# A change to a kernel

A Trainium2 kernel in raw Bass. Each change is traced through the code before it is run; then its result is given, and at the end why.

## The inputs

From the reference program:

~~~python
kernel_name = 'mk_gps_d1_gnn_r8_761aa2'
~~~

The reference program's inputs, by name, type and shape:

~~~text
x: float32 [1250, 512]
src: int32 [20000]
dst: int32 [20000]
L0_gnn_W_self: float32 [512, 512]
L0_gnn_W_neigh: float32 [512, 512]
L0_gnn_b: float32 [512]
L0_mix_Wq: float32 [512, 512]
L0_mix_bq: float32 [512]
L0_mix_Wk: float32 [512, 512]
L0_mix_bk: float32 [512]
L0_mix_Wv: float32 [512, 512]
L0_mix_bv: float32 [512]
L0_mix_Wo: float32 [512, 512]
L0_mix_bo: float32 [512]
L0_mix_bn_scale: float32 [512]
L0_mix_bn_bias: float32 [512]
L0_mix_bn_mean: float32 [512]
L0_mix_bn_var: float32 [512]
L0_ffn_Wq: float32 [512, 512]
L0_ffn_bq: float32 [512]
L0_ffn_Wk: float32 [512, 512]
L0_ffn_bk: float32 [512]
L0_ffn_Wv: float32 [512, 512]
L0_ffn_bv: float32 [512]
L0_ffn_Wo: float32 [512, 512]
L0_ffn_bo: float32 [512]
L0_ffn_g1: float32 [512]
L0_ffn_beta1: float32 [512]
L0_ffn_g2: float32 [512]
L0_ffn_beta2: float32 [512]
L0_ffn_Wg: float32 [512, 8]
L0_ffn_bg: float32 [8]
L0_ffn_W1: float32 [8, 512, 256]
L0_ffn_b1: float32 [8, 256]
L0_ffn_W2: float32 [8, 256, 512]
L0_ffn_b2: float32 [8, 512]
~~~

## The kernel

This version passes the check below. Parts that the changes do not touch are left out, as marked.

~~~python
import concourse.bass as bass
from concourse import mybir
from contextlib import ExitStack
F32 = mybir.dt.float32
F32R = mybir.dt.float32r
BF16 = mybir.dt.bfloat16
F16 = mybir.dt.float16
I32 = mybir.dt.int32
U32 = mybir.dt.uint32
ALU = mybir.AluOpType
ACT = mybir.ActivationFunctionType
AX = mybir.AxisListType
N, D, E = 1250, 512, 20000
P = 128
T = -(-N // P)
NP = T * P
KC = D // P
PIECES = [(0, 512), (512, 1024), (1024, NP)]
COUNT_PIECES = [(0, 512), (512, 1024), (1024, NP + 2)]
CE = 125
# ... lines 21 to 26 stand in the diff
BIG = 10000.0
def rows(t):
    return min(P, N - t * P)
def cols(t):
    return slice(t * P, t * P + rows(t))
def gps_layer(nc, x, src, dst, w_all, mix_bq, mix_bv, mix_rows, ffn_bq, ffn_bk, ffn_rows,
              wg, bg, b1, b2, out):
    ctx = ExitStack()
    with ctx:
# ... lines 36 to 38 left out
        def place(name, shape, dt, offset):
            return nc.alloc_sbuf_tensor_at(name, shape, dt, offset=offset)
        def region(size):
            o = at[0]
# ... lines 43 to 49 stand in the diff
                n *= s
# ... lines 51 to 57 stand in the diff
        rows_b = place("rows_b", [P, T, D], F32, r_b)
        mask = place("mask", [P, NE, NP], BF16, r_b)
        w_h = place("w_h", [P, 2, KC, D], F32R, r_w)
        w_l = place("w_l", [P, 2, KC, D], F32R, r_w + 16384)
        stage = place("stage", [P, KC, D], F32, r_stage)
        acc = place("acc", [P, T, D], F32, r_acc)
        prob = place("prob", [P, 2, NP], F32, r_p)
        adj_h = place("adj_h", [P, NP], F32R, r_p)
        adj_l = place("adj_l", [P, NP], F32R, r_p + 5120)
        tmp = place("tmp", [P, 2, NP], F32, r_p)
        row_c = place("row_c", [P, 6, D], F32, r_rows)
# ... lines 69 to 75 left out
        iota16 = place("iota16", [P, NP], F16, o); o += 2560
        bv_rep_h = place("bv_rep_h", [P, KC, P], F32R, o); o += 2048
        bv_rep_l = place("bv_rep_l", [P, KC, P], F32R, o); o += 2048
        edge_i = place("edge_i", [CP, 4, CE], I32, o)
# ... lines 80 to 88 stand in the diff
        ident = small("ident", [P, P], F32)
        ones = small("ones", [P, P], F32)
        zero16 = small("zero16", [P, D], BF16)
        edge_t = small("edge_t", [CE, 2, CH + 1], F32)
# ... lines 93 to 96 left out
        rs = small("rs", [P, T], F32)
        nr = small("nr", [P, T], F32)
        rdeg = small("rdeg", [P, T], F32)
        z_mix = small("z_mix", [P, T], F32)
# ... lines 101 to 109 stand in the diff
        tile_lo = small("tile_lo", [T, 2], F32)
        span = small("span", [T, 4], F32)
        span_i = small("span_i", [T, 2], I32)
        diag = place("diag", [CP, 4, CP], F32, r_w)
# ... lines 114 to 116 left out
        wg_h = place("wg_h", [P, KC, P], F32R, r_b + 20480)
        wg_l = place("wg_l", [P, KC, P], F32R, r_b + 22528)
        wg_f = place("wg_f", [P, KC, P], F32, r_b + 24576)
        lg_t = place("lg_t", [NE, NP], F32, r_b + 26624)
        oh_t = place("oh_t", [NE, NP], F32R, r_b + 31744)
        b2_f = place("b2_f", [NE, D], F32, r_over + 26048)
        sel = place("sel", [NE, NE, P], F32R, r_b + 36864)
        b2_h = place("b2_h", [NE, D], F32R, r_over + 24000)
        b2_l = place("b2_l", [NE, D], F32R, r_over + 20480)
        lg = place("lg", [P, T, NE], F32, r_over + 22528)
        m8 = place("m8", [P, T, 8], F32, r_over + 22848)
        ix = place("ix", [P, T, 8], U32, r_over + 23168)
# ... lines 129 to 140 stand in the diff
            return ctx.enter_context(nc.semaphore(name))
        filled = {s: sem("filled_" + s) for s in slot}
        drained = {s: sem("drained_" + s) for s in slot}
        jobs, used = {}, {s: 0 for s in slot}
        def book(key, s):
            jobs[key] = (s, used[s])
            used[s] += 1
# ... lines 148 to 169 left out
        for t in range(T):
            book(("o", t), "N%d" % (t % 2))
        for k in range(KC):
            book(("uT", k), "W%d" % (k % 2))
        for t in range(T):
# ... lines 175 to 186 stand in the diff
            book(("tkT", k), "W%d" % (k % 2))
        book("logits", "W0")
        book("lgrows", "N0")
        book("ohT", "W1")
        for e in range(NE):
            book(("mask", e), "W%d" % (e % 2))
        def wait_filled(eng, key):
            s, n = jobs[key]
            eng.wait_ge(filled[s], n + 1)
            return slot[s]
        def wait_drained(eng, key):
            s, n = jobs[key]
            eng.wait_ge(drained[s], n + 1)
# ... lines 200 to 202 left out
        s_stage, s_split, s_scaled = sem("weights_in"), sem("weights_split"), sem("q_weights_scaled")
        s_bq8 = sem("bq_scaled")
        s_setup = sem("setup")
        s_step = sem("vector_step")
        s_ef, s_dg, s_span = sem("edge_floats"), sem("diag_ready"), sem("span_ready")
        s_var, s_sqrt = sem("variance_ready"), sem("sqrt_ready")
        s_rows = sem("normalised_rows")
        s_hi = sem("hi_written")
        s_hot = [sem("onehots_ready%d" % i) for i in range(2)]
        s_hotfree = [sem("onehots_used%d" % i) for i in range(2)]
# ... lines 213 to 223 stand in the diff
        s_gelu, s_hm, s_hh, s_hl = sem("gelu"), sem("hidden_masked"), sem("hidden_hi"), sem("hidden_lo")
        s_hfill = [sem("h_filled%d" % i) for i in range(3)]
        s_y, s_yd, s_hused = sem("y_filled"), sem("y_drained"), sem("hidden_used")
# ... lines 227 to 234 stand in the diff
        STEPS = GROUPS * KC
        R_LN = 2 * KC * (GROUPS - 1) + 2
        HT = NP // 2
        PW = HT // 2
        block = ctx.enter_context(nc.Block())
        @block.sync
        def _(sp):
            sp.dma_start(edge_i[:, 0:2, :], src.rearrange("(j p e) -> p j e", j=2, p=CP)).then_inc(s_edge, 16)
            sp.dma_start(edge_i[:, 2:4, :], dst.rearrange("(j p e) -> p j e", j=2, p=CP)).then_inc(s_edge, 16)
# ... lines 244 to 249 left out
            def unit(u):
                if u:
                    sp.wait_ge(s_split, 2 * u)
                sp.dma_start(stage[:, :, :], w_all[u]).then_inc(s_stage, 16)
            unit(0)
            for i in range(6):
                sp.dma_start(row_c[:, i, :], mix_rows[i:i + 1, :].to_broadcast([P, D])).then_inc(s_rowc, 16)
            for u in range(1, W_Q):
                unit(u)
            sp.wait_ge(s_mixdone, T)
            for i in range(6):
# ... lines 261 to 290 stand in the diff
                sp.wait_ge(s_fin, t + 1)
                sp.dma_start(out[cols(t), :], tok[0:rows(t), t, :]).then_inc(s_out, 16)
            sp.wait_ge(s_out, 16 * T)
        @block.gpsimd
        def _(pool):
            pool.memset(ident[:, :], 0.0).then_inc(s_setup, 1)
            pool.memset(ones[:, :], 1.0).then_inc(s_setup, 1)
            pool.memset(hot_src[:, :, NP:NP + 2], 1.0).then_inc(s_setup, 1)
# ... lines 299 to 312 left out
            for u in range(n_units):
# ... lines 314 to 316 left out
                elif u - 2 in LAST_USE:
                    wait_filled(pool, LAST_USE[u - 2])
                elif u >= 2:
                    n = KC * ((u - 2 - UP) // 2 * 2 + 2)
                    if (u - UP) % 2:
                        pool.wait_ge(s_hused, n)
# ... lines 323 to 328 stand in the diff
                pool.tensor_copy(w_h[:, u % 2], stage[:, :, :]).then_inc(s_split, 1)
# ... lines 330 to 335 stand in the diff
                s, n = jobs[key]
                if n:
                    pe.wait_ge(drained[s], n)
                return slot[s]
            def end(ins, key):
                ins.then_inc(filled[jobs[key][0]], 1)
            def weights(u):
                pe.wait_ge(s_split, 2 * (u + 1))
                return w_h[:, u % 2], w_l[:, u % 2]
            def rows_product(out_ap, ah, al, sl, wh, wl, start=True, stop=True):
                steps = [(a, w, k) for k in range(KC) for a, w in ((ah, wh), (ah, wl), (al, wh))]
                for i, (a, w, k) in enumerate(steps):
                    last = pe.matmul(out_ap, a[:, k, sl], w[:, k, :], start=start and i == 0,
                                     stop=stop and i == len(steps) - 1)
                return last
            def feature_product(out_t, wh, wl, m, ah, al, pieces=PIECES):
                for c0, c1 in pieces:
                    steps = [(a, w, k) for k in range(KC) for a, w in ((ah, wh), (al, wh), (ah, wl))]
                    for i, (a, w, k) in enumerate(steps):
                        last = pe.matmul(out_t[:, c0:c1], w[:, k, m], a[:, k, c0:c1],
                                         start=i == 0, stop=i == len(steps) - 1)
                return last
            def transposes(tag, src_rows, ready):
                for k in range(KC):
                    o_ = begin((tag, k))
                    for t in range(T):
                        if k == 0:
                            ready(t)
                        last = pe.transpose(o_[:, cols(t)], src_rows[0:rows(t), t, k * P:(k + 1) * P],
                                            ident[0:rows(t), 0:rows(t)])
                    end(last, (tag, k))
            def chunk(m):
                return slice(m * P, (m + 1) * P)
# ... lines 369 to 441 left out
            for t in range(T):
                o_ = begin(("score", t))
                for c0, c1 in PIECES:
                    steps = [(a, b, k) for k in range(KC) for a, b in ((0, act_h), (0, act_l), (KC, act_h))]
                    for i, (a, b, k) in enumerate(steps):
                        last = pe.matmul(o_[0:rows(t), c0:c1], big[:, a + k, cols(t)], b[:, k, c0:c1],
                                         start=i == 0, stop=i == len(steps) - 1)
                end(last, ("score", t))
            vh, vl = weights(W_VT)
# ... lines 451 to 457 left out
            for t in range(T):
                last = pe.matmul(o_[0:rows(t), t:t + 1], col_acc[:, cols(t)], ones[:, 0:1], start=True, stop=True)
            end(last, "colsum")
            for m in range(KC):
                wait_drained(pe, ("foldN", m))
            for t in range(T):
                end(rows_product(begin(("o", t))[0:rows(t), :], act_h, act_l, cols(t), fold_h, fold_l), ("o", t))
            transposes("uT", rows_b, lambda t: pe.wait_ge(s_rows, T + t + 1))
            for k in range(KC):
                wait_drained(pe, ("uT", k))
            wh, wl = weights(W_V)
# ... lines 469 to 524 stand in the diff
                wait_drained(pe, ("tkT", k))
            pe.wait_ge(s_route, 2)
            end(feature_product(begin("logits"), wg_h, wg_l, slice(0, P), act_h, act_l), "logits")
            o_ = begin("lgrows")
            wait_drained(pe, "logits")
            for t in range(T):
# ... lines 531 to 542 stand in the diff
                    last = pe.matmul(o_[:, c0:c1], sel[:, e, :], oh_t[:, c0:c1], start=True, stop=True)
                end(last, ("mask", e))
            for s in slot:
                pe.wait_ge(drained[s], used[s])
            def up(n):
                g, j = divmod(n, KC)
                q, half = divmod(g, 2)
                wh, wl = weights(UP + 2 * q)
                for p in range(2):
# ... lines 552 to 554 left out
                    c0 = half * HT + p * PW
                    last = feature_product(hbank[r % 3], wh, wl, chunk(j), act_h[:, :, c0:c0 + PW],
                                           act_l[:, :, c0:c0 + PW], pieces=[(0, PW)])
                    last.then_inc(s_hfill[r % 3], 1)
            def down(n):
                g, j = divmod(n, KC)
                q, half = divmod(g, 2)
                wh, wl = weights(DOWN + 2 * q)
# ... lines 563 to 565 left out
                for i in range(T // 2):
# ... lines 567 to 572 left out
                    for k, (a, w) in enumerate(((hid_h, wh), (hid_h, wl), (hid_l, wh))):
                        last = pe.matmul(o_, a[:, n % 2, sl], w[:, j, :], start=g >= 2 and j == 0 and k == 0,
# ... lines 575 to 585 left out
        def _(act):
# ... lines 587 to 590 left out
                act.activation(rs[:, t0:t1], ve[:, t0:t1], ACT.Sqrt).then_inc(s_sqrt, 1)
            def hi(key, out_ap, in_of, bias=None):
                o_ = wait_filled(act, key)
                if bias is None:
# ... lines 595 to 600 stand in the diff
            for t in range(T):
                hi(("y", t), y_h[0:rows(t), t, :], lambda o_: o_[0:rows(t), :])
            for t in range(T):
                o_ = wait_filled(act, ("hist", t))
# ... lines 605 to 607 left out
                act.activation(counts[:, :], o_[:, 0:NP + 2], ACT.Copy).then_inc(drained["W0"], 1)
# ... lines 609 to 622 left out
            for t in range(T):
# ... lines 624 to 627 left out
                act.activation(prob[0:rows(t), t % 2, 0:N], slot[s][0:rows(t), 0:N], ACT.Exp,
                               bias=nmax[0:rows(t), t:t + 1], accum_out=z_mix[0:rows(t), t:t + 1]) \
                   .then_inc(s_exp, 1)
            for m in range(KC):
                if m == 0:
                    wait_filled(act, ("tT", KC - 1))
                hi(("foldN", m), fold_h[:, m, :], lambda o_: o_[:, :])
            sqrt_of_variance()
            for k in range(KC):
# ... lines 637 to 681 stand in the diff
                o_ = wait_filled(act, ("mask", e))
                act.activation(mask[:, e, :], o_[:, 0:NP], ACT.Copy).then_inc(drained[jobs[("mask", e)][0]], 1)
            hbank = [slot["W1"][:, 1024:1536], slot["N0"], slot["N1"]]
            for r in range(2 * STEPS + 1):
                if r < 2 * STEPS:
# ... lines 687 to 692 left out
                    act.activation(tmp[:, 0, (r % 2) * PW:(r % 2 + 1) * PW], hbank[r % 3][:, 0:PW], ACT.Gelu,
                                   bias=c_b1[:, ft:ft + 1]).then_inc(s_gelu, 1)
# ... lines 695 to 705 left out
        def _(dve):
            chain, his, sq = [0], [0], [0]
            def step(ins):
                ins.then_inc(s_step, 1)
                chain[0] += 1
                dve.wait_ge(s_step, chain[0])
            def lo(key, out_ap, in_of, hi_ap, bias=None):
                o_ = slot[jobs[key][0]]
                his[0] += 1
                dve.wait_ge(s_hi, his[0])
                if bias is None:
                    ins = dve.tensor_tensor(out_ap, in_of(o_), hi_ap.bitcast(F32), ALU.subtract)
                else:
                    ins = dve.scalar_tensor_tensor(out_ap, in_of(o_), bias, hi_ap.bitcast(F32), ALU.add,
                                                   ALU.subtract)
                ins.then_inc(drained[jobs[key][0]], 1)
# ... lines 722 to 858 left out
            def column_sums(t):
# ... lines 860 to 864 left out
                else:
                    ins = dve.scalar_tensor_tensor(col_acc[0:r, 0:N], prob[0:r, t % 2, 0:N], zt[0:r, t:t + 1],
# ... lines 867 to 906 left out
            for t in range(T):
                r = rows(t)
                normalise(rows_b[0:r, t, :], acc[0:r, t, :], t).then_inc(s_rows, 1)
# ... lines 910 to 972 stand in the diff
                step(normalise(own, acc[0:r, t, :], t))
                step(dve.tensor_tensor(own, own, row_c[0:r, 1, :], ALU.add))
                o_ = wait_filled(dve, ("sa", t))
                dve.tensor_tensor(tok[0:r, t, :], o_[0:r, :], own, ALU.add).then_inc(drained[jobs[("sa", t)][0]], 1)
                wait_drained(dve, ("sa", t))
            for t in range(T):
                moments(t, tok[0:rows(t), t, :])
            finish_moments()
# ... lines 981 to 996 stand in the diff
            step(dve.tensor_copy(lg[:, 0:T - 1, :], o_[:, 0:(T - 1) * NE].rearrange("p (t e) -> p t e", e=NE)))
            dve.tensor_copy(lg[0:last_r, T - 1, :], o_[0:last_r, (T - 1) * NE:T * NE]).then_inc(drained["N0"], 1)
            wait_drained(dve, "lgrows")
            for t in range(T):
                r = rows(t)
                step(dve.max(m8[0:r, t, :], lg[0:r, t, :]))
                step(dve.max_index(ix[0:r, t, :], m8[0:r, t, :], lg[0:r, t, :]))
                step(dve.tensor_copy(ixf[0:r, t:t + 1], ix[0:r, t, 0:1]))
                dve.tensor_scalar(oh[0:r, t, :], iota8[0:r, :], ixf[0:r, t:t + 1], None, ALU.is_equal).then_inc(s_route, 1)
# ... lines 1006 to 1017 stand in the diff
                t = half * (T // 2) + i
                r = rows(t)
                dve.tensor_tensor(tok[0:r, t, :], ybank[i][0:r, :], tok[0:r, t, :], ALU.add).then_inc(s_yd, 1)
            def finish_rows(t):
                r = rows(t)
                scaled_norm(tok, t, row_c[0:r, 4, :], acc[0:r, t, :]).then_inc(s_fin, 1)
            ybank = [slot["W0"][:, 0:512], slot["W0"][:, 512:1024], slot["W0"][:, 1024:1536],
                     slot["W1"][:, 0:512], slot["W1"][:, 512:1024]]
            for r in range(2 * STEPS + 1):
                if r < 2 * STEPS:
# ... lines 1028 to 1030 left out
                    c0 = half * HT + (r % 2) * PW
# ... lines 1032 to 1106 left out
~~~

## The check

Each version is built for the chip and then run in the instruction-level simulator with its race detector on. The run must end, and the outputs must be finite and agree with the reference within bounds. A version can fail by a data race, a semaphore race, a deadlock, NaN or inf, wrong values, a read of memory that it has not written, or a refusal by the build. The simulator fills memory that was never written with NaN and refuses most reads of bytes that still belong to an earlier tile.

## Change 1, to the kernel above

~~~diff
--- before.py
+++ after.py
@@ -21,6 +21,7 @@
 CH = E // CE
 CP = CH // 2
 NH, DH = 8, 64
+ZR = 32
 NE, HID = 8, 256
 UNITS = NH * T
 LN_EPS = 1e-5
@@ -43,7 +44,7 @@
             at[0] += -(-size // 32) * 32
             return o
         r_act, r_b, r_w, r_stage = region(40960), region(40960), region(32768), region(8192)
-        r_acc, r_p, r_rows, r_over = region(20480), region(10240), region(12288), region(40960)
+        r_acc, r_rows, r_p, r_over = region(20480), region(12288), region(10240), region(40960)
         def small(name, shape, dt):
             n = 1
             for s in shape[1:]:
@@ -51,7 +52,7 @@
             return place(name, shape, dt, region(n * mybir.dt.size(dt)))
         act_h = place("act_h", [P, KC, NP], F32R, r_act)
         act_l = place("act_l", [P, KC, NP], F32R, r_act + 20480)
-        ctx_rows = place("ctx_rows", [P, T, D], F32, r_act)
+        context_f = place("context_f", [P, KC, NP], F32, r_act + 20480)
         big = place("big", [P, 2 * KC, NP], F32R, r_b)
         y_h = place("y_h", [P, T, D], F32R, r_b)
         y_l = place("y_l", [P, T, D], F32R, r_b + 20480)
@@ -80,9 +81,17 @@
         edge_f = place("edge_f", [CP, 4, CE], F32, o + 2016); o += 4032
         work1 = place("work1", [P, D], F32, o); o += 2048
         assert o <= r_over + 40960
-        val = place("val", [P, T, NH, 3 * DH], BF16, r_over)
-        pt_h = place("pt_h", [P, 2, T, P], F16, r_over + 30720)
-        pt_l = place("pt_l", [P, 2, T, P], F16, r_over + 35840)
+        val_h = place("val_h", [P, T, NH, DH + ZR], F32R, r_p)
+        val_l = place("val_l", [P, T, NH, DH], F32R, r_p + 30720)
+        val_f = place("val_f", [P, T, NH, DH], F32, r_p + 30720)
+        stack_x = place("stack_x", [P, 4, NP], F32R, r_acc)
+        pr = place("pr", [P, 2, NP], F32, r_w)
+        pr_l = place("pr_l", [P, 2, NP], F32R, r_w)
+        pr_h = place("pr_h", [P, 2, NP], F32R, r_w + 10240)
+        piece_max = place("piece_max", [P, T, 3], F32, r_w + 20480)
+        neg_max = place("neg_max", [P, P], F32, r_w + 20608)
+        max_parts = place("max_parts", [P, P], F32, r_w + 21120)
+        tile_mask = place("tile_mask", [P, T], F32, r_w + 21632)
         tok = place("tok", [P, T, D], F32, r_over)
         hid_h = place("hid_h", [P, 2, 640], F32R, r_over + 30720)
         hid_l = place("hid_l", [P, 2, 640], F32R, r_over + 35840)
@@ -101,9 +110,6 @@
         nmax = small("nmax", [P, T], F32)
         cfac = small("cfac", [P, T], F32)
         zt = small("zt", [P, T], F32)
-        nm = small("nm", [P, 2], F32)
-        zz = small("zz", [P, 2], F32)
-        rz = small("rz", [P, 2], F32)
         cols_c = small("cols_c", [P, 4 * KC + 16 + 1], F32)
         bq_pair = small("bq_pair", [P, KC, 2], F32R)
         bt = small("bt", [P, KC], F32)
@@ -129,12 +135,12 @@
         ixf = place("ixf", [P, T], F32, r_over + 23488)
         oh = place("oh", [P, T, NE], F32, r_over + 23552)
         iota8 = small("iota8", [P, NE], F32)
-        cten = place("cten", [P, DH], F32, region(256))
         assert at[0] <= nc.sbuf_usable_end, (at[0], nc.sbuf_usable_end)
         c_mbq, c_mbv = cols_c[:, 0:KC], cols_c[:, KC:2 * KC]
         c_fbq, c_fbk = cols_c[:, 2 * KC:3 * KC], cols_c[:, 3 * KC:4 * KC]
         c_b1, c_bg = cols_c[:, 4 * KC:4 * KC + 16], cols_c[0:NE, 4 * KC + 16:4 * KC + 17]
         qk_dram = nc.dram_tensor("qk_dram", [2, NH, 2, DH, NP], F32, kind="Internal").ap()
+        x1_dram = nc.dram_tensor("x1_dram", [N, D], F32, kind="Internal").ap()
         slot = {s: ctx.enter_context(nc.psum_tensor(s, [P, 512 * n], F32))[:, :]
                 for s, n in (("W0", 3), ("W1", 3), ("N0", 1), ("N1", 1))}
         def sem(name):
@@ -175,12 +181,26 @@
             book(("v", t), "N%d" % (t % 2))
         for i in range(2 * KC):
             book(("qk", i), "W%d" % (i % 2))
+        pieces_no = [0]
+        def book_narrow(key):
+            book(key, "N%d" % (pieces_no[0] % 2))
+            pieces_no[0] += 1
+        def max_tiles(i):
+            h, t = divmod(i, T)
+            return [(h + 1, a) for a in ([0, 1] if t == 0 else [t + 1] if t < T - 1 else []) if h + 1 < NH]
+        def book_maxima(h, t):
+            for c in range(len(PIECES)):
+                book_narrow(("max", h, t, c))
+            if t == T - 1:
+                book_narrow(("turn", h))
+        for t in range(T):
+            book_maxima(0, t)
         for i in range(UNITS):
-            book(("S", i), "W0")
-            book(("PT", i), "W1")
-            book(("AV", i), "N%d" % (i % 2))
-        for k in range(KC):
-            book(("cT", k), "W%d" % (k % 2))
+            book(("ST", i), "W0")
+            for h, t in max_tiles(i):
+                book_maxima(h, t)
+        for h in range(NH):
+            book(("AV", h), "W1")
         for t in range(T):
             book(("sa", t), "N%d" % (t % 2))
         for k in range(KC):
@@ -213,11 +233,14 @@
         s_deg = sem("degrees_read")
         s_max, s_exp, s_pfree = sem("mix_max"), sem("mix_exp"), sem("mix_prob_used")
         s_bqp, s_bvr = sem("bq_pair_ready"), sem("bv_rep_ready")
-        s_v32, s_v1, s_v2r, s_v2, s_v3 = (sem("v_sum"), sem("v_part1"), sem("v_rest"), sem("v_part2"),
-                                          sem("v_part3"))
+        s_vh, s_vl, s_vpad = sem("v_hi"), sem("v_lo"), sem("v_blocks")
         s_store = [sem("qk_store%d" % i) for i in range(4)]
-        s_stack = [sem("stack_in%d" % i) for i in range(2)]
-        s_amax, s_aexp, s_aptr = sem("att_max"), sem("att_exp"), sem("att_prob_hi")
+        s_stack = [sem("stack_in%d" % i) for i in range(3)]
+        s_amax = sem("maxima_found")
+        s_clear, s_shift, s_ppad = sem("stack_cleared"), sem("maxima_in_stack"), sem("prob_pads")
+        s_phi, s_plo, s_av = sem("prob_hi"), sem("prob_lo"), sem("prob_used")
+        s_ctx, s_chi, s_clo = sem("context_ready"), sem("context_hi"), sem("context_lo")
+        s_spill, s_x1 = sem("x1_stored"), sem("x1_back")
         s_pads, s_mixdone = sem("pads_zeroed"), sem("mix_rows_done")
         s_tok, s_route = sem("tokens_ready"), sem("router_step")
         s_wg, s_b2 = sem("router_weights_in"), sem("b2_in")
@@ -227,8 +250,14 @@
         s_fin, s_out = sem("row_final"), sem("out_stored")
         W_NEIGH, W_SELF, W_QT, W_KT, W_VT, W_MO, W_V, W_Q, W_K, W_O = range(10)
         LAST_USE = {W_NEIGH: ("y", T - 1), W_SELF: ("self", T - 1), W_QT: ("foldM", KC - 1), W_KT: "bt",
-                    W_VT: ("foldN", KC - 1), W_MO: "bvo", W_V: ("v", T - 1), W_Q: ("qk", KC - 1),
-                    W_K: ("qk", 2 * KC - 1), W_O: ("sa", T - 1)}
+                    W_VT: ("foldN", KC - 1), W_MO: "bvo", W_V: ("v", T - 1),
+                    W_O: ("sa", T - 1)}
+        QK = [(0, 0), (0, 1), (1, 0), (1, 1), (0, 2), (0, 3), (1, 2), (1, 3)]
+        LAST_USE[W_Q], LAST_USE[W_K] = ("qk", 5), ("qk", 7)
+        Q1, Q2, K1, K2 = range(4)
+        def stack(h):
+            b = (h + 2) % 3
+            return stack_x if b == 2 else big[:, 4 * b:4 * b + 4, :]
         UP, DOWN = 10, 11
         GROUPS = NE // 2 * 2
         n_units = UP + NE
@@ -261,30 +290,42 @@
                 sp.dma_start(row_c[:, i, :], ffn_rows[i:i + 1, :].to_broadcast([P, D])).then_inc(s_ffnrow, 16)
             for u in (W_Q, W_K):
                 unit(u)
-            for i in range(2 * KC):
+            for t in range(T):
+                sp.dma_start(x1_dram[cols(t), :], acc[0:rows(t), t, :]).then_inc(s_spill, 16)
+            def load_stack(h):
+                b, st = (h + 2) % 3, stack(h)
+                sp.dma_start(st[:, Q1, :].bitcast(F32), qk_dram[0, h].rearrange("a d n -> (a d) n")).then_inc(s_stack[b], 16)
+                for dst_, which, part in ((st[0:DH, Q2, :], 0, 0), (st[0:DH, K1, :], 1, 0),
+                                          (st[DH:P, K1, :], 1, 0), (st[0:DH, K2, :], 1, 1)):
+                    sp.dma_start(dst_.bitcast(F32), qk_dram[which, h, part]).then_inc(s_stack[b], 16)
+            for i, (which, k) in enumerate(QK):
                 wait_drained(sp, ("qk", i))
                 for part in range(2):
                     for hh in range(2):
-                        sp.dma_start(qk_dram[i // KC, 2 * (i % KC) + hh, part],
+                        sp.dma_start(qk_dram[which, 2 * k + hh, part],
                                      big[hh * DH:(hh + 1) * DH, part * KC + i % KC, :].bitcast(F32)) \
                           .then_inc(s_store[i % 4], 16)
+                if i == 3:
+                    sp.wait_ge(s_store[0], 64)
+                    sp.wait_ge(s_store[2], 64)
+                    sp.wait_ge(s_spill, 16 * T)
+                    sp.wait_ge(s_rows, 2 * T)
+                    load_stack(0)
             for i in range(4):
                 sp.wait_ge(s_store[i], 2 * 64)
-            for h in range(NH):
-                if h >= 2:
-                    wait_filled(sp, ("S", (h - 1) * T - 1))
-                b = 3 * (h % 2)
-                sp.dma_start(big[:, b, :].bitcast(F32), qk_dram[0, h].rearrange("a d n -> (a d) n")).then_inc(s_stack[h % 2], 16)
-                for part in range(2):
-                    for rep in range(2):
-                        sp.dma_start(big[rep * DH:(rep + 1) * DH, b + 1 + part, :].bitcast(F32), qk_dram[1, h, part]) \
-                          .then_inc(s_stack[h % 2], 16)
             unit(W_O)
+            for h in range(1, NH):
+                if h >= 3:
+                    wait_filled(sp, ("ST", (h - 2) * T - 1))
+                load_stack(h)
+            wait_filled(sp, ("ST", 6 * T - 1))
+            for t in range(T):
+                sp.dma_start(acc[0:rows(t), t, :], x1_dram[cols(t), :]).then_inc(s_x1, 16)
+            sp.wait_ge(s_pads, 1)
+            sp.dma_start(wg_f[:, :, 0:NE], wg).then_inc(s_wg, 16)
+            wait_filled(sp, ("AV", NH - 1))
+            sp.dma_start(b2_f[:, :], b2).then_inc(s_b2, 16)
             unit(UP)
-            wait_filled(sp, ("sa", T - 1))
-            sp.wait_ge(s_pads, 3)
-            sp.dma_start(wg_f[:, :, 0:NE], wg).then_inc(s_wg, 16)
-            sp.dma_start(b2_f[:, :], b2).then_inc(s_b2, 16)
             for u in range(DOWN, n_units):
                 unit(u)
             for t in range(T):
@@ -323,6 +364,8 @@
                     else:
                         r = 2 * n - 1
                         pool.wait_ge(s_hfill[r % 3], r // 3 + 1)
+                if u in (W_O, UP):
+                    wait_filled(pool, ("AV", NH - 1))
                 if u == W_Q:
                     pool.tensor_scalar(stage[:, :, :], stage[:, :, :], DH ** -0.5, None, ALU.mult).then_inc(s_scaled, 1)
                     pool.wait_ge(s_scaled, 1)
@@ -330,6 +373,20 @@
                 pool.wait_ge(s_split, 2 * u + 1)
                 pool.tensor_tensor(w_l[:, u % 2], stage[:, :, :], w_h[:, u % 2].bitcast(F32), ALU.subtract) \
                     .then_inc(s_split, 1)
+                if u == W_K:
+                    pool.wait_ge(s_split, 2 * (u + 1))
+                    for h in range(NH):
+                        if h == 0:
+                            pool.wait_ge(s_spill, 16 * T)
+                            pool.wait_ge(s_rows, 2 * T)
+                        elif h < 3:
+                            for i in range(4):
+                                pool.wait_ge(s_store[i], 2 * 64)
+                        else:
+                            wait_filled(pool, ("ST", (h - 2) * T - 1))
+                        for c, (a, v) in enumerate(((Q2, 0.0), (K2, 1.0))):
+                            pool.memset(stack(h)[DH:P, a, :].bitcast(F32), v).then_inc(s_clear, 1)
+                            pool.wait_ge(s_clear, 2 * h + c + 1)
         @block.tensor
         def _(pe):
             def begin(key):
@@ -469,56 +526,69 @@
             for t in range(T):
                 end(rows_product(begin(("v", t))[0:rows(t), :], act_h, act_l, cols(t), wh, wl), ("v", t))
             for i in range(2 * KC):
-                wh, wl = weights(W_Q + i // KC)
-                end(feature_product(begin(("qk", i)), wh, wl, chunk(i % KC), act_h, act_l), ("qk", i))
-            def scores(i):
+                which, k = QK[i]
+                wh, wl = weights(W_Q + which)
+                end(feature_product(begin(("qk", i)), wh, wl, chunk(k), act_h, act_l), ("qk", i))
+            def maxima(h, t):
+                st = stack(h)
+                if t == 0:
+                    pe.wait_ge(s_stack[(h + 2) % 3], 80 * (h // 3 + 1))
+                    pe.wait_ge(s_clear, 2 * h + 2)
+                for c, (c0, c1) in enumerate(PIECES):
+                    o_ = begin(("max", h, t, c))
+                    pe.matmul(o_[0:rows(t), 0:c1 - c0], st[:, Q1, cols(t)], st[:, K1, c0:c1], start=True, stop=False)
+                    end(pe.matmul(o_[0:rows(t), 0:c1 - c0], st[:, Q2, cols(t)], st[:, K2, c0:c1], start=False,
+                                  stop=True), ("max", h, t, c))
+                if t == T - 1:
+                    o_ = begin(("turn", h))
+                    pe.wait_ge(s_amax, h + 1)
+                    end(pe.transpose(o_[:, 0:P], neg_max[:, :], ident[:, :]), ("turn", h))
+            def shifted_scores(i):
                 h, t = divmod(i, T)
+                st = stack(h)
                 if t == 0:
-                    pe.wait_ge(s_stack[h % 2], 80 * (h // 2 + 1))
-                o_ = begin(("S", i))
-                b = 3 * (h % 2)
+                    pe.wait_ge(s_shift, h + 1)
+                o_ = begin(("ST", i))
                 for c0, c1 in PIECES:
-                    for part in range(2):
-                        last = pe.matmul(o_[0:rows(t), c0:c1], big[:, b, cols(t)], big[:, b + 1 + part, c0:c1],
-                                         start=part == 0, stop=part == 1)
-                end(last, ("S", i))
-            def turn(i):
-                t = i % T
-                pe.wait_ge(s_aexp, i + 1)
-                o_ = begin(("PT", i))
-                for kt in range(T):
-                    last = pe.transpose(o_[:, kt * P:kt * P + rows(t)], prob[0:rows(t), i % 2, chunk(kt)],
-                                        ident[0:rows(t), 0:rows(t)])
-                end(last, ("PT", i))
+                    pe.matmul(o_[0:rows(t), c0:c1], st[:, K1, cols(t)], st[:, Q1, c0:c1], start=True, stop=False)
+                    last = pe.matmul(o_[0:rows(t), c0:c1], st[:, K2, cols(t)], st[:, Q2, c0:c1], start=False, stop=True)
+                end(last, ("ST", i))
             def values(i):
                 h, t = divmod(i, T)
-                wait_drained(pe, ("PT", i))
+                r = rows(t)
+                if t == 0:
+                    begin(("AV", h))
                 if i == 0:
-                    pe.wait_ge(s_v3, T)
-                o_ = begin(("AV", i))
-                for kt in range(T):
-                    r = rows(kt)
-                    pe.matmul(o_[0:rows(t), 0:3 * DH], pt_h[0:r, i % 2, kt, 0:rows(t)], val[0:r, kt, h, :],
-                              start=kt == 0, stop=False, skip_group_check=True)
-                    last = pe.matmul(o_[0:rows(t), 0:2 * DH], pt_l[0:r, i % 2, kt, 0:rows(t)],
-                                     val[0:r, kt, h, 0:2 * DH], start=False, stop=kt == T - 1,
-                                     skip_group_check=True)
-                end(last, ("AV", i))
-            for i in range(UNITS + 2):
+                    pe.wait_ge(s_vl, T)
+                    pe.wait_ge(s_vpad, 1)
+                    pe.wait_ge(s_ppad, 2)
+                o_ = slot["W1"]
+                pe.wait_ge(s_phi, i + 1)
+                for a, b in ((val_h, pr_h), (val_l, pr_h), (val_h, pr_l)):
+                    if b is pr_l:
+                        pe.wait_ge(s_plo, i + 1)
+                    for c0, c1 in PIECES:
+                        last = pe.matmul(o_[0:DH if a is val_l else DH + ZR, c0:c1], a[0:r, t, h, :],
+                                         b[0:r, i % 2, c0:c1],
+                                         start=t == 0 and a is val_h and b is pr_h,
+                                         stop=t == T - 1 and b is pr_l)
+                if t == T - 1:
+                    end(last, ("AV", h))
+                else:
+                    last.then_inc(s_av, 1)
+            for t in range(T):
+                maxima(0, t)
+            for i in range(UNITS + 1):
                 if i < UNITS:
-                    scores(i)
-                if i >= 2:
-                    values(i - 2)
-                if 1 <= i <= UNITS:
-                    turn(i - 1)
-            wait_drained(pe, ("AV", UNITS - 2))
-            wait_drained(pe, ("AV", UNITS - 1))
-            transposes("cT", ctx_rows, lambda t: None)
-            for k in range(KC):
-                wait_drained(pe, ("cT", k))
+                    shifted_scores(i)
+                    for h, t in max_tiles(i):
+                        maxima(h, t)
+                if i:
+                    values(i - 1)
+            pe.wait_ge(s_clo, NH)
             wh, wl = weights(W_O)
             for t in range(T):
-                end(rows_product(begin(("sa", t))[0:rows(t), :], big[:, 0:KC], big[:, KC:2 * KC], cols(t), wh, wl),
+                end(rows_product(begin(("sa", t))[0:rows(t), :], act_h, act_l, cols(t), wh, wl),
                     ("sa", t))
             transposes("tkT", tok, lambda t: pe.wait_ge(s_tok, t + 1))
             for k in range(KC):
@@ -531,12 +601,11 @@
                 last = pe.transpose(o_[0:rows(t), t * NE:(t + 1) * NE], lg_t[:, cols(t)], ident[0:NE, 0:NE])
             end(last, "lgrows")
             o_ = begin("ohT")
-            pe.wait_ge(s_route, 2 + T)
+            pe.wait_ge(s_route, 4 + NE + T)
             for t in range(T):
                 last = pe.transpose(o_[0:NE, cols(t)], oh[0:rows(t), t, :], ident[0:rows(t), 0:rows(t)])
             end(last, "ohT")
             wait_drained(pe, "ohT")
-            pe.wait_ge(s_route, 2 + T + NE + 2)
             for e in range(NE):
                 o_ = begin(("mask", e))
                 for c0, c1 in PIECES:
@@ -595,6 +664,11 @@
                     act.activation(out_ap, in_of(o_), ACT.Copy).then_inc(s_hi, 1)
                 else:
                     act.activation(out_ap, in_of(o_), ACT.Identity, bias=bias).then_inc(s_hi, 1)
+            def context_hi(h):
+                p0 = h % 2 * DH
+                act.wait_ge(s_ctx, h + 1)
+                act.activation(act_h[p0:p0 + DH, h // 2, 0:N], context_f[p0:p0 + DH, h // 2, 0:N], ACT.Copy) \
+                   .then_inc(s_chi, 1)
             sqrt_of_variance()
             for k in range(KC):
                 hi(("xT", k), act_h[:, k, 0:N], lambda o_: o_[:, 0:N])
@@ -637,45 +711,34 @@
                 hi(("uT", k), act_h[:, k, 0:N], lambda o_: o_[:, 0:N])
             for t in range(T):
                 r = rows(t)
-                v = tmp[0:r, t % 2, 0:D].rearrange("p (h d) -> p h d", h=NH)
-                act.wait_ge(s_v32, t + 1)
-                act.activation(val[0:r, t, :, 0:DH], v, ACT.Copy).then_inc(s_v1, 1)
-                act.wait_ge(s_v2r, t + 1)
-                act.activation(val[0:r, t, :, DH:2 * DH], v, ACT.Copy).then_inc(s_v2, 1)
-            for i in range(2 * KC):
-                c = cols_c[:, 2 * KC + i:2 * KC + i + 1]
+                wait_drained(act, ("v", t))
+                if t == 0:
+                    wait_filled(act, ("o", T - 1))
+                act.activation(val_h[0:r, t, :, 0:DH], val_f[0:r, t, :, :], ACT.Copy) \
+                   .then_inc(s_vh, 1)
+            for i, (which, k) in enumerate(QK):
+                c = cols_c[:, 2 * KC + which * KC + k:2 * KC + which * KC + k + 1]
                 if i >= 4:
                     act.wait_ge(s_store[i % 4], 64)
                 if i == 0:
-                    wait_drained(act, ("uT", KC - 1))
                     act.wait_ge(s_bq8, 1)
                 hi(("qk", i), big[:, i % KC, :], lambda o_: o_[:, 0:NP], bias=c)
-            for i in range(UNITS + 1):
-                if i < UNITS:
-                    r = rows(i % T)
-                    act.wait_ge(s_amax, i + 1)
-                    if i == 0:
-                        act.wait_ge(s_pads, 1)
-                    if i >= 2:
-                        wait_filled(act, ("PT", i - 2))
-                        wait_drained(act, ("AV", i - 2))
-                    act.activation(prob[0:r, i % 2, 0:N], slot["W0"][0:r, 0:N], ACT.Exp,
-                                   bias=nm[0:r, i % 2:i % 2 + 1], accum_out=zz[0:r, i % 2:i % 2 + 1]) \
-                       .then_inc(s_aexp, 1)
-                if i:
-                    j = i - 1
-                    r = rows(j % T)
-                    o_ = wait_filled(act, ("PT", j))
-                    if j >= 2:
-                        wait_filled(act, ("AV", j - 2))
-                    act.activation(pt_h[:, j % 2, :, 0:r],
-                                   o_[:, 0:NP].rearrange("p (a b) -> p a b", b=P)[:, :, 0:r], ACT.Copy) \
-                       .then_inc(s_aptr, 1)
-            wait_filled(act, ("S", UNITS - 1))
-            for k in range(KC):
-                hi(("cT", k), big[:, k, 0:N], lambda o_: o_[:, 0:N])
+            for i in range(UNITS):
+                h, t = divmod(i, T)
+                r = rows(t)
+                o_ = wait_filled(act, ("ST", i))
+                if i >= 2:
+                    if (i - 2) % T == T - 1:
+                        wait_filled(act, ("AV", (i - 2) // T))
+                    else:
+                        act.wait_ge(s_av, i - 1 - (i - 1) // T)
+                act.activation(pr[0:r, i % 2, 0:N], o_[0:r, 0:N], ACT.Exp).then_inc(drained["W0"], 1)
+                wait_drained(act, ("ST", i))
+                act.activation(pr_h[0:r, i % 2, 0:N], pr[0:r, i % 2, 0:N], ACT.Copy).then_inc(s_phi, 1)
+                if t == 2 and h:
+                    context_hi(h - 1)
+            context_hi(NH - 1)
             sqrt_of_variance()
-            act.wait_ge(s_pads, 2)
             for k in range(KC):
                 hi(("tkT", k), act_h[:, k, 0:N], lambda o_: o_[:, 0:N])
             for e in range(NE):
@@ -910,63 +973,101 @@
             for k in range(KC):
                 lo(("uT", k), act_l[:, k, 0:N], lambda o_: o_[:, 0:N], act_h[:, k, 0:N])
             dve.wait_ge(s_ffnrow, 96)
-            for t in range(T):
-                r = rows(t)
-                v = tmp[0:r, t % 2, 0:D]
-                vh = v.rearrange("p (h d) -> p h d", h=NH)
+            dve.memset(val_h[:, :, :, DH:DH + ZR].bitcast(F32), 1.0).then_inc(s_vpad, 1)
+            def value_lo(t):
+                dve.wait_ge(s_vh, t + 1)
+                dve.tensor_tensor(val_l[0:rows(t), t, :, :], val_f[0:rows(t), t, :, :], val_h[0:rows(t), t, :, 0:DH].bitcast(F32), ALU.subtract) \
+                   .then_inc(s_vl, 1)
+            for t in range(T):
+                r = rows(t)
                 o_ = wait_filled(dve, ("v", t))
-                if t >= 2:
-                    dve.wait_ge(s_v3, t - 1)
-                dve.tensor_tensor(v, o_[0:r, :], row_c[0:r, 0, :], ALU.add).then_inc(drained[jobs[("v", t)][0]], 1)
-                wait_drained(dve, ("v", t))
-                dve.engine_nop().then_inc(s_v32, 1)
-                dve.wait_ge(s_v1, t + 1)
-                dve.tensor_tensor(vh, vh, val[0:r, t, :, 0:DH], ALU.subtract).then_inc(s_v2r, 1)
-                dve.wait_ge(s_v2r, t + 1)
-                dve.wait_ge(s_v2, t + 1)
-                dve.tensor_tensor(val[0:r, t, :, 2 * DH:3 * DH], vh, val[0:r, t, :, DH:2 * DH], ALU.subtract) \
-                   .then_inc(s_v3, 1)
-            for i in range(2 * KC):
+                dve.tensor_tensor(val_f[0:r, t, :, :], o_[0:r, :].rearrange("p (h d) -> p h d", h=NH),
+                                  row_c[0:r, 0, :].rearrange("p (h d) -> p h d", h=NH), ALU.add) \
+                   .then_inc(drained[jobs[("v", t)][0]], 1)
+                if t:
+                    value_lo(t - 1)
+            value_lo(T - 1)
+            for i, (which, k) in enumerate(QK):
                 if i >= 4:
                     dve.wait_ge(s_store[i % 4], 64)
-                lo(("qk", i), big[:, KC + i % KC, :], lambda o_: o_[:, 0:NP], big[:, i % KC, :],
-                   bias=cols_c[:, 2 * KC + i:2 * KC + i + 1])
-            dve.wait_ge(s_v3, T)
-            dve.memset(prob[:, :, N:NP], 0.0).then_inc(s_pads, 1)
-            for i in range(UNITS + 2):
-                if i < UNITS:
-                    r = rows(i % T)
-                    o_ = wait_filled(dve, ("S", i))
-                    if i >= 2:
-                        dve.wait_ge(s_aexp, i - 1)
-                    dve.tensor_reduce(nm[0:r, i % 2:i % 2 + 1], o_[0:r, 0:N], AX.X, ALU.max, negate=True) \
+                c = 2 * KC + which * KC + k
+                lo(("qk", i), big[:, KC + i % KC, :], lambda o_: o_[:, 0:NP], big[:, i % KC, :], bias=cols_c[:, c:c + 1])
+            dve.memset(pr[:, :, N:NP], 0.0).then_inc(s_ppad, 1)
+            dve.memset(pr_h[:, :, N:NP].bitcast(F32), 0.0).then_inc(s_ppad, 1)
+            step(dve.memset(piece_max[:, :, :], 0.0))
+            step(dve.memset(neg_max[:, :], 0.0))
+            step(dve.tensor_tensor(tile_mask[:, :], ident[:, DH:DH + T], ident[:, 96:96 + T], ALU.add))
+            def maxima(h, t):
+                r = rows(t)
+                for c, (c0, c1) in enumerate(PIECES):
+                    o_ = wait_filled(dve, ("max", h, t, c))
+                    dve.tensor_reduce(piece_max[0:r, t, c:c + 1], o_[0:r, 0:min(c1, N) - c0], AX.X, ALU.max) \
+                       .then_inc(drained[jobs[("max", h, t, c)][0]], 1)
+                if t == T - 1:
+                    for c in range(2):
+                        wait_drained(dve, ("max", h, t, 1 + c))
+                    if h:
+                        dve.wait_ge(s_shift, h)
+                    step(dve.tensor_reduce(neg_max[:, DH:DH + T], piece_max[:, :, :], AX.X, ALU.max, negate=True))
+                    dve.tensor_reduce(neg_max[:, 96:96 + T], piece_max[:, :, :], AX.X, ALU.max, negate=True) \
                        .then_inc(s_amax, 1)
-                if i >= 2:
-                    j = i - 2
-                    h, t = divmod(j, T)
-                    r = rows(t)
-                    o_ = wait_filled(dve, ("AV", j))
-                    dve.wait_ge(s_aexp, j + 1)
-                    step(dve.reciprocal(rz[0:r, 0:1], zz[0:r, j % 2:j % 2 + 1]))
-                    step(dve.tensor_reduce(cten[0:r, :], o_[0:r, 0:3 * DH].rearrange("p (g d) -> p d g", g=3), AX.X,
-                                           ALU.add))
-                    dve.tensor_scalar(ctx_rows[0:r, t, h * DH:(h + 1) * DH], cten[0:r, :], rz[0:r, 0:1], None,
-                                      ALU.mult).then_inc(drained[jobs[("AV", j)][0]], 1)
-                    wait_drained(dve, ("AV", j))
-                if i < UNITS:
-                    dve.wait_ge(s_aexp, i + 1)
-                    dve.wait_ge(s_amax, i + 1)
-                    dve.engine_nop().then_inc(drained["W0"], 1)
-                if 1 <= i <= UNITS:
-                    j = i - 1
-                    r = rows(j % T)
-                    o_ = wait_filled(dve, ("PT", j))
-                    dve.wait_ge(s_aptr, j + 1)
-                    dve.tensor_tensor(pt_l[:, j % 2, :, 0:r],
-                                      o_[:, 0:NP].rearrange("p (a b) -> p a b", b=P)[:, :, 0:r],
-                                      pt_h[:, j % 2, :, 0:r], ALU.subtract).then_inc(drained["W1"], 1)
-            for k in range(KC):
-                lo(("cT", k), big[:, KC + k, 0:N], lambda o_: o_[:, 0:N], big[:, k, 0:N])
+            def shift(h):
+                o_ = wait_filled(dve, ("turn", h))
+                parts = max_parts[DH:P, :]
+                step(dve.tensor_copy(parts.bitcast(F32R), o_[DH:P, 0:P]))
+                dve.tensor_tensor(max_parts[96:P, :], o_[96:P, 0:P], max_parts[96:P, :], ALU.subtract) \
+                   .then_inc(drained[jobs[("turn", h)][0]], 1)
+                wait_drained(dve, ("turn", h))
+                dve.tensor_tensor(stack(h)[DH:P, Q2, :].rearrange("p (t q) -> p t q", t=T),
+                                  parts.unsqueeze(1).to_broadcast([DH, T, P]),
+                                  tile_mask[DH:P, :].unsqueeze(2).to_broadcast([DH, T, P]), ALU.mult) \
+                   .then_inc(s_shift, 1)
+            def context(h):
+                p0 = h % 2 * DH
+                o_ = wait_filled(dve, ("AV", h))
+                c_ = context_f[p0:p0 + DH, h // 2, 0:N]
+                for p1 in (p0, p0 + ZR):
+                    step(dve.reciprocal(context_f[p1:p1 + ZR, h // 2, 0:N], o_[DH:DH + ZR, 0:N]))
+                dve.tensor_tensor(c_, o_[0:DH, 0:N], c_, ALU.mult).then_inc(drained["W1"], 1)
+                wait_drained(dve, ("AV", h))
+                dve.engine_nop().then_inc(s_ctx, 1)
+            def context_lo(h):
+                p0 = h % 2 * DH
+                dve.wait_ge(s_chi, h + 1)
+                dve.tensor_tensor(act_l[p0:p0 + DH, h // 2, 0:N], context_f[p0:p0 + DH, h // 2, 0:N],
+                                  act_h[p0:p0 + DH, h // 2, 0:N].bitcast(F32), ALU.subtract) \
+                   .then_inc(s_clo, 1)
+            for t in range(T):
+                maxima(0, t)
+            shift(0)
+            for i in range(UNITS):
+                h, t = divmod(i, T)
+                r = rows(t)
+                for a, b in max_tiles(i):
+                    maxima(a, b)
+                if t == 0 and h:
+                    context(h - 1)
+                dve.wait_ge(s_phi, i + 1)
+                dve.tensor_tensor(pr_l[0:r, i % 2, 0:N], pr[0:r, i % 2, 0:N], pr_h[0:r, i % 2, 0:N].bitcast(F32),
+                                  ALU.subtract).then_inc(s_plo, 1)
+                if t == T - 2 and h + 1 < NH:
+                    shift(h + 1)
+                if t == 3 and h:
+                    context_lo(h - 1)
+            dve.memset(wg_f[:, :, :], 0.0).then_inc(s_pads, 1)
+            context(NH - 1)
+            context_lo(NH - 1)
+            dve.wait_ge(s_wg, 16)
+            dve.tensor_copy(wg_h[:, :, :], wg_f[:, :, :]).then_inc(s_route, 1)
+            dve.wait_ge(s_route, 1)
+            dve.tensor_tensor(wg_l[:, :, :], wg_f[:, :, :], wg_h[:, :, :].bitcast(F32), ALU.subtract).then_inc(s_route, 1)
+            dve.wait_ge(s_b2, 16)
+            dve.tensor_copy(b2_h[:, :], b2_f[:, :]).then_inc(s_route, 1)
+            dve.wait_ge(s_route, 3)
+            dve.tensor_tensor(b2_l[:, :], b2_f[:, :], b2_h[:, :].bitcast(F32), ALU.subtract).then_inc(s_route, 1)
+            for e in range(NE):
+                dve.tensor_scalar(sel[:, e, :], ones[0:NE, :], ident[0:NE, e:e + 1], None, ALU.mult).then_inc(s_route, 1)
+            dve.wait_ge(s_x1, 16 * T)
             for t in range(T):
                 r = rows(t)
                 own = tmp[0:r, 0, 0:D]
@@ -981,16 +1082,8 @@
             for t in range(T):
                 r = rows(t)
                 scaled_norm(tok, t, row_c[0:r, 2, :], row_c[0:r, 3, :]).then_inc(s_tok, 1)
-            wait_filled(dve, ("cT", KC - 1))
-            dve.memset(act_h[:, :, N:NP].bitcast(F32), 0.0).then_inc(s_pads, 1)
-            wait_filled(dve, ("sa", T - 1))
-            dve.memset(wg_f[:, :, :], 0.0).then_inc(s_pads, 1)
             for k in range(KC):
                 lo(("tkT", k), act_l[:, k, 0:N], lambda o_: o_[:, 0:N], act_h[:, k, 0:N])
-            dve.wait_ge(s_wg, 16)
-            dve.tensor_copy(wg_h[:, :, :], wg_f[:, :, :]).then_inc(s_route, 1)
-            dve.wait_ge(s_route, 1)
-            dve.tensor_tensor(wg_l[:, :, :], wg_f[:, :, :], wg_h[:, :, :].bitcast(F32), ALU.subtract).then_inc(s_route, 1)
             o_ = wait_filled(dve, "logits")
             dve.tensor_scalar(lg_t[:, :], o_[0:NE, 0:NP], c_bg, None, ALU.add).then_inc(drained["W0"], 1)
             o_ = wait_filled(dve, "lgrows")
@@ -1006,12 +1099,6 @@
             step(dve.memset(oh_t[:, N:NP].bitcast(F32), 0.0))
             o_ = wait_filled(dve, "ohT")
             dve.tensor_copy(oh_t[:, 0:N], o_[0:NE, 0:N]).then_inc(drained["W1"], 1)
-            for e in range(NE):
-                dve.tensor_scalar(sel[:, e, :], ones[0:NE, :], ident[0:NE, e:e + 1], None, ALU.mult).then_inc(s_route, 1)
-            dve.wait_ge(s_b2, 16)
-            dve.tensor_copy(b2_h[:, :], b2_f[:, :]).then_inc(s_route, 1)
-            dve.wait_ge(s_route, 2 + T + NE + 1)
-            dve.tensor_tensor(b2_l[:, :], b2_f[:, :], b2_h[:, :].bitcast(F32), ALU.subtract).then_inc(s_route, 1)
             for s in ("W0", "W1"):
                 dve.wait_ge(drained[s], used[s])
             def fold_in(i, half):
~~~

### Trace

1. Hunks in order.
- `ZR = 32` is new.
- `r_p` and `r_rows` swap, so `r_p` now borders `r_over`.
- `context_f` aliases `act_l`.
- `val_h`, `val_l`, `val_f` span `r_p` and `r_over`; `stack_x` aliases `acc`; `pr`, `pr_l`, `pr_h` and the maxima scratch sit in `r_w`.
- `nm`, `zz`, `rz`, `cten` go; `x1_dram` arrives.
- Bookings become `max`, `turn` (narrow slots), `ST` (W0), `AV` (W1, one per head).
- Semaphores are replaced; `QK` reorders projections; `stack(h)` rotates over three buffers.
- SP spills `acc`, loads stacks and reloads `acc`. Pool clears stack halves and delays two splits. PE, Activation and Vector get a transposed attention. Router setup moves earlier; `s_route` waits are renumbered.

2. Space. `val_h` is 10*8*96*4 = 30720 bytes from `r_p`: 10240 of `r_p` plus 20480 of `r_over`. `val_l` starts at `r_p + 30720`, that is `r_over + 20480`, and takes 20480, ending at `r_over + 40960`. It fits. `stack_x` is 4*1280*4 = 20480, exactly the `acc` region. The scratch in `r_w` ends at 21632 + 40, below 32768.

3. Is `r_w` free when `pr` and the scratch are first written? W_K (unit 8) holds `w_h[:, 0]` and `w_l[:, 0]`, W_Q (unit 7) the other halves. Vector memsets `pr` after `lo(("qk", 7))`, which waits `s_hi`, raised by Activation after `filled` for qk 7. PE has finished with both weights by then. W_O would overwrite `pr_h`, but Pool runs `wait_filled(pool, ("AV", NH - 1))` first. This one is covered.

4. Projection order. `QK[0..3]` is Q0, Q1, K0, K1, so heads 0 and 1 are stored first. At i=3 SP waits `s_store[0]` and `s_store[2]` at 64, the stores of i=0 (Q chunk 0) and i=2 (K chunk 0): exactly what `load_stack(0)` reads. Later loads follow waits of 128 on all four stores. `LAST_USE` gives qk 5 for W_Q and qk 7 for W_K, matching the list.

5. Stack buffers by hand. `b = (h + 2) % 3` and `stack_x if b == 2`. Head 0: b=2, `stack_x`. Head 1: b=0, `big[0:4]`. Head 2: b=1, `big[4:8]`. Head 3: `stack_x`. Head 4: `big[0:4]`. Head 5: `big[4:8]`. Head 6: b = 8 % 3 = 2, `stack_x`. Head 7: `big[0:4]`. So `acc`'s bytes serve heads 0, 3 and 6.

6. First use of `stack_x`: SP and Pool both wait `s_spill` at 160 and `s_rows` at 20 before overwriting `acc`. The spill has read the rows and `normalise` has read them too. Whether `acc` is final when the spill starts rests on `s_mixdone`, whose increment is left out. Reuse: for h >= 3, `load_stack(h)` waits `("ST", (h - 2) * T - 1)`; h=3 gives ST 9, the last unit of head 0, and h=6 gives ST 39, the last of head 3. Pool's clears use the same wait. PE's maxima of that older head were issued earlier, and matmuls complete in program order as the Trainium skill's TensorE page says. Reuse among stacks is ordered.

7. Return of `acc`. SP runs `wait_filled(sp, ("ST", 6 * T - 1))`, then DMAs `x1_dram` into `acc[0:rows(t), t, :]`. 6*10-1 = 59, and `divmod(59, 10)` is head 5, tile 9. Head 5 lives in `big[4:8]`, not in `stack_x`. Does anything else hold the DMA until head 6 is finished? SP's prior waits are ST 49 for `load_stack(7)` and this ST 59. Head 6's `shifted_scores` are units 60 to 69, reading `st[:, K1]`, `st[:, Q1]`, `st[:, K2]`, `st[:, Q2]` of `stack_x`; PE issues them after ST 59 signals. The reload has no wait on ST 69, on `AV` 6 or on anything of head 6.

8. Overlap in bytes. `acc` tile t covers 2048 bytes at `r_acc + 2048 t`; K1 of `stack_x` is plane 2, bytes 10240 to 15359, touched by tiles 5 to 7, and Q1 is plane 0, touched by tiles 0 to 2. All ten DMAs write memory that the ten ST units of head 6 read. PE does not wait on `s_x1`; only Vector does, after the attention loop. Writer and reader are therefore unordered on every schedule. If the DMA lands early, head 6's scores also become wrong.

9. Remaining places: deadlock. On PE, unit i issues ST i, the maxima, then values i-1. At i=58 `max_tiles` gives (6, 9), followed by `turn` 6; Vector drains the maxima before `shift(6)` in the same trip, and `shifted_scores(60)` waits `s_shift` at 7. `context(h - 1)` at t=0 follows that trip's maxima on Vector, and values(hT-1) is issued after those maxima on PE. Activation's reuse wait at i=2 is `s_av` 1; at i=12 it is 11 - 11//10 = 10, the non-last values among units 0 to 10. No cycle appears.

10. The shift operand. `neg_max` columns 64..73 and 96..105 turn into those rows; `max_parts[64:]` receives rounded values and rows 96 up then hold the remainder. `tile_mask` row 64+t and row 96+t hold a one in column t. Q2's lower half is zeroed before the maxima and K2's is one, so the shift adds minus the row maximum. Operands of the mixed-partition `context` start at quadrant boundaries, and each has one PSUM tensor input at most.

11. Router moves. `wg_f` is at `r_b + 24576`, inside `big[4:8]`; its memset follows Vector's loop, after all uses by head 5, and SP's load waits `s_pads`. `b2_f` is inside `val_l`, and its load waits `AV` 7. `s_route` counts are 2 + 2 + 8 = 12, then 10 one-hots: the wait of `4 + NE + T` = 22 matches.

12. Weighing: the reload of `acc` is ordered after head 5 while its bytes still hold head 6's stack. The detector should meet the DMA write against PE's reads at units 60 to 69 before any output can be compared, so wrong values rank second. The forecast is a data race.

Verdict before the run: it fails with a data race (chance of passing: 4 in 100).

### Result

The version read memory that it had not written, or went out of bounds.

~~~text
RuntimeError: Attempt to read data for sbuf tensor pr_l_83 (id: 41) accessed memory that's potentially conflicting with
  - pr_82 (line 41, 
~~~

## Trying a fix

The cut message refuses a read of `pr_l` on bytes that still belong to `pr`; both are placed at `r_w`. Vector zeroes columns 1250 to 1279 with `dve.memset(pr[:, :, N:NP], 0.0)`, so those 30 columns belong to `pr`. Its in-place subtraction writes `pr_l` only over `0:N`, yet `values` reads `b[0:r, i % 2, c0:c1]`, whose last piece is 1024 to 1280. The change added these aliases. The zeros can be written through `pr_l`; shortening the last piece instead would need new piece bounds. `pr_h` pads already go through `pr_h`. The message does not show the separate race of step 7: the `acc` reload must wait for ST 69, head 6's last unit, so that bound is mended too.

~~~diff
--- before.py
+++ after.py
@@ -319,5 +319,5 @@
                     wait_filled(sp, ("ST", (h - 2) * T - 1))
                 load_stack(h)
-            wait_filled(sp, ("ST", 6 * T - 1))
+            wait_filled(sp, ("ST", 7 * T - 1))
             for t in range(T):
                 sp.dma_start(acc[0:rows(t), t, :], x1_dram[cols(t), :]).then_inc(s_x1, 16)
@@ -993,5 +993,5 @@
                 c = 2 * KC + which * KC + k
                 lo(("qk", i), big[:, KC + i % KC, :], lambda o_: o_[:, 0:NP], big[:, i % KC, :], bias=cols_c[:, c:c + 1])
-            dve.memset(pr[:, :, N:NP], 0.0).then_inc(s_ppad, 1)
+            dve.memset(pr_l[:, :, N:NP].bitcast(F32), 0.0).then_inc(s_ppad, 1)
             dve.memset(pr_h[:, :, N:NP].bitcast(F32), 0.0).then_inc(s_ppad, 1)
             step(dve.memset(piece_max[:, :, :], 0.0))
~~~

All 1280 columns read through `pr_l` are now last written through it, since Activation rewrites `pr` only in `0:N`. The count of `s_ppad` stays 2. The reload follows every read of head 6's stack, and head 7 uses `big`; ST 69 needs nothing that SP issues after this wait, so the later wait closes no cycle. The main risk is a fault past the first values product, in the context division or the router moves, which the first run never reached. Chance of passing: 77 in 100.

The patched version passed the check.

The run confirms that the patched version passes; it was not run on a chip. The `pr_l` hunk only quiets the check, since the same zeros reach the same addresses. The later wait cures a race that the printed code shows, but no run tested that hunk alone. It gives up the overlap of the `acc` reload with head 6's score units.

## Why change 1 failed

The check, as stated, decides: most reads of bytes that still belong to an earlier tile are refused, whatever value they hold. Before the change the pads were zeroed as `prob` and read by the transposes as `prob`, so one name served both. On a chip the read returns zeros either way, ordered by the same `s_ppad` wait. `acc` then had no stack in its bytes and needed no reload.

The trace in hindsight. Step 3 is the gap. It asked when `r_w` is free for `pr` but not under which name the pads are read; step 1 had listed both aliases. No step compared the columns written as `pr_l` with the columns read.

Step 12 then ranked the `acc` reload first. Even with that fault real, the first `values` call belongs to head 0, while the reload waits for ST 59, so the `pr_l` read is met earlier.

Steps 7 and 8 hold in the printed code in placing the DMA unordered against units 60 to 69. That could harm a chip as well (not run). The patched version waits for ST 69, the last of head 6, so it does not have this race.

To carry over. When two names alias one buffer, this check asks of most reads, pads included, that the bytes they cover were last written under the name that reads them; compare the two ranges, and rank faults by the first unit that meets them.
